# A change to a kernel

A Trainium2 kernel in raw Bass. Each change is traced through the code before it is run; then its result is given, and at the end why.

## The kernel

This version passes the check below. Parts that the changes do not touch are left out, as marked.

~~~python
from contextlib import ExitStack
import concourse.bass as bass
from concourse import mybir
F32 = mybir.dt.float32
F32R = mybir.dt.float32r
BF16 = mybir.dt.bfloat16
I32 = mybir.dt.int32
U32 = mybir.dt.uint32
U16 = mybir.dt.uint16
ACT = mybir.ActivationFunctionType
ALU = mybir.AluOpType
AX_X = mybir.AxisListType.X
P = 128
HEADS = 8
HD = 32
EPS = 1e-5
MASKED = -(2.0 ** 100)
HALF_EDGE = 8128.0
FLOOR = 1e-30
LIMIT = 2.0e17
CHUNK = 512
TILES = CHUNK // P
RING = 12
SLOTS = 3
RSQRT_GUESS = 0x5F3759DF
NEWTON = 3
WARM = 2
HALF = 2
def graph_attention(nc, x, adj, nodemask, h_target, ln1_scale, ln1_bias, Wq, bq, Wk, bk, Wv, bv, Wo, bo,
                    ln2_scale, ln2_bias, W1, W2, out):
    S, D = x.shape
    FF = W1.shape[1]
    NCH = S // CHUNK
    ST = S // P
    DC = D // P
    FC = FF // P
    GROUPS = D // P
    PER = P // HD
    PAIRS = PER // 2
    GT = GROUPS * ST
    NT = NCH * GT
    QSCALE = float(HD) ** -0.5
    LAST = NCH - 1
    ADDED = [0, 1, 3, 5, 7, 9, 11, 13]
    TAKEN = [i for i in range(ST) if i not in ADDED]
    OPS = (len(ADDED) - 1) * PAIRS
    def place(k):
        return k // GT, k % GT // ST, k % ST
    def added_through(k, pair):
        c, g, i = place(k)
        return (c * GROUPS + g) * OPS + max(ADDED.index(i) - 1, 0) * PAIRS + pair + 1
# ... lines 52 to 55 left out
    sums_saved = nc.dram_tensor("sums_saved", [HEADS, S], F32).ap()
    inverse_saved = nc.dram_tensor("inverse_saved", [HEADS, S], F32).ap()
    k_hi_saved = nc.dram_tensor("k_hi_saved", [P, GROUPS, S], F32).ap()
    k_lo_saved = nc.dram_tensor("k_lo_saved", [P, GROUPS, S], F32).ap()
    q_hi_saved = nc.dram_tensor("q_hi_saved", [P, GROUPS, S], F32).ap()
    q_lo_saved = nc.dram_tensor("q_lo_saved", [P, GROUPS, S], F32).ap()
    v_saved = nc.dram_tensor("v_saved", [P, ST, D], F32).ap()
    ht_saved = nc.dram_tensor("ht_saved", [P, ST, D], F32).ap()
    PACK = CHUNK * HEADS // P
    with ExitStack() as ctx:
        def sb(name, shape, dt, scope=ctx):
            return scope.enter_context(nc.sbuf_tensor(name, shape, dt))
        def sem(name):
            return ctx.enter_context(nc.semaphore(name))
        slot = [ctx.enter_context(nc.psum_tensor(f"slot{i}", [P, 2, CHUNK], F32)) for i in range(SLOTS)]
        acc = ctx.enter_context(nc.psum_tensor("acc", [P, 2, CHUNK], F32))
        slot4 = [s[:].rearrange("p a (b c) -> p (a b) c", c=D) for s in slot]
        acc4 = acc[:].rearrange("p a (b c) -> p (a b) c", c=D)
        VECTORS = (ln1_scale, ln1_bias, bk, bq, ln2_scale, ln2_bias, bv)
        NV = DC * len(VECTORS) + ST
# ... lines 76 to 81 left out
        nodes = sb("nodes", [P, ST], F32)
        qbias = sb("qbias", [P, GROUPS], F32)
        warm = sb("warm", [P, 1], F32)
        stats = sb("stats", [P, TILES, 6], F32)
        moments = sb("moments", [P, ST, 2], F32)
        second = sb("second", [P, TILES, 2], F32)
        second_t = sb("second_t", [P, TILES, 2], F32)
        shift = sb("shift", [P, ST, 1], F32)
        spread = sb("spread", [P, ST, 1], F32)
        newton = sb("newton", [P, TILES, 1], F32)
        rstd = sb("rstd", [P, ST, 1], F32)
        shift_t = sb("shift_t", [P, ST, 1], F32)
        spread_t = sb("spread_t", [P, ST, 1], F32)
        rstd_t = sb("rstd_t", [P, ST, 1], F32)
        largest = sb("largest", [P, 2], F32)
        largest_all = sb("largest_all", [P, 1], F32)
        largest_one = sb("largest_one", [1, 1], F32)
        flag = sb("flag", [1, 1], I32)
        row_index = sb("row_index", [P, ST], U32)
        sums = sb("sums", [P, NCH, PACK], F32)
        inverses = sb("inverses", [P, NCH, PACK], F32)
        wo = sb("wo", [P, DC, D], F32)
        gamma1_row = sb("gamma1_row", [P, D], F32)
        rest_row = sb("rest_row", [P, D], F32)
        inverse = sb("inverse", [P, GROUPS, CHUNK], F32)
        htn = sb("htn", [P, ST, D], F32)
        with ExitStack() as late:
            w1_lo = sb("w1_lo", [P, DC, FF], F32R, late)
            w2_lo = sb("w2_lo", [P, FC, D], F32R, late)
        maskT = sb("maskT", [P, 2, ST, CHUNK], BF16)
        att = ctx.enter_context(ExitStack())
        with ExitStack() as late:
            g_hi = sb("g_hi", [P, FC, CHUNK], F32R, late)
            g_lo = sb("g_lo", [P, FC, CHUNK], F32R, late)
            xr = sb("xr", [P, TILES, D], F32, late)
            out_T = sb("out_T", [P, DC, CHUNK], F32, late)
            g_full = sb("g_full", [P, 2, CHUNK], F32, late)
            result = sb("result", [P, TILES, D], F32, late)
        k_hi = sb("k_hi", [P, GROUPS, S], F32R, att)
        k_lo = sb("k_lo", [P, GROUPS, S], F32R, att)
        V = sb("V", [P, ST, D], F32, att)
        with ExitStack() as late:
            w1_hi = sb("w1_hi", [P, DC, FF], F32R, late)
            w2_hi = sb("w2_hi", [P, FC, D], F32R, late)
        q_hi, q_lo = [None, None], [None, None]
        q_hi[0] = sb("q_hi0", [P, GROUPS, CHUNK], F32R, att)
        q_lo[0] = sb("q_lo0", [P, GROUPS, CHUNK], F32R, att)
        adj_raw = sb("adj_raw", [P, 2, S], BF16, att)
        q_hi[1] = sb("q_hi1", [P, GROUPS, CHUNK], F32R, att)
        q_lo[1] = sb("q_lo1", [P, GROUPS, CHUNK], F32R, att)
        with ExitStack() as early:
            xs = sb("xs", [P, ST, D], F32, early)
            masked_beta = sb("masked_beta", [P, DC, S], F32, early)
            hsT = [sb(f"hsT{i}", [P, DC, CHUNK], F32, early) for i in range(2)]
            wk = sb("wk", [P, DC, D], F32, early)
            wv = sb("wv", [P, DC, D], F32, early)
            wq = sb("wq", [P, DC, D], F32, early)
            node_row = sb("node_row", [P, S], BF16, early)
        with ExitStack() as slow:
            logits = sb("logits", [P, 2, S // 2], F32, slow)
            turned = sb("turned", [P, ST, P], F32, slow)
            slow_q_hi = sb("slow_q_hi", [P, GROUPS, P], F32R, slow)
            slow_q_lo = sb("slow_q_lo", [P, GROUPS, P], F32R, slow)
            slow_adj = sb("slow_adj", [P, 2, S // 2], BF16, slow)
            slow_max = sb("slow_max", [P, 2], F32, slow)
            slow_sum = sb("slow_sum", [P, 2], F32, slow)
            slow_context = sb("slow_context", [P, GROUPS, P], F32, slow)
            slow_w1 = sb("slow_w1", [P, DC, FF], F32, slow)
            slow_w2 = sb("slow_w2", [P, FC, D], F32, slow)
            slow_x = sb("slow_x", [P, D], F32, slow)
            slow_y = sb("slow_y", [P, D], F32, slow)
            slow_yT = sb("slow_yT", [P, DC, P], F32, slow)
            slow_hidden = sb("slow_hidden", [P, FC, P], F32, slow)
            slow_result = sb("slow_result", [P, D], F32, slow)
            slow_gamma = sb("slow_gamma", [P, D], F32, slow)
            slow_beta = sb("slow_beta", [P, D], F32, slow)
        with ExitStack() as first_group:
            q_hi_staged = [sb(f"q_hi_staged{i}", [P, GROUPS, CHUNK], F32R, first_group) for i in range(NCH - 2)]
            q_lo_staged = [sb(f"q_lo_staged{i}", [P, GROUPS, CHUNK], F32R, first_group) for i in range(NCH - 2)]
        context = sb("context", [P, GROUPS, S], F32, att)
        with ExitStack() as late:
            yT_hi = sb("yT_hi", [P, DC, CHUNK], F32R, late)
            yT_lo = sb("yT_lo", [P, DC, CHUNK], F32R, late)
            yT = [sb(f"yT{i}", [P, DC, CHUNK], F32, late) for i in range(2)]
        probs = sb("probs", [P, RING, 2, CHUNK], F32, att)
        added_up = sb("added_up", [P, PAIRS, 2, CHUNK], F32, att)
        sums_wide = sb("sums_wide", [P, CHUNK], F32, att)
        raw = maskT[:, (LAST - 1) % 2].rearrange("p i t -> p (i t)").bitcast(F32)
        w1_raw = raw[:, 0:DC * FF].rearrange("p (c n) -> p c n", c=DC)
        w2_raw = raw[:, DC * FF:DC * FF + FC * D].rearrange("p (f d) -> p f d", f=FC)
        first = maskT[:, 1].rearrange("p i t -> p (i t)").bitcast(F32)
        bv_wide = first[:, 0:DC * P].rearrange("p (c n) -> p c n", c=DC)
        bo_row = first[:, DC * P:DC * P + D]
        x_in = [sem(f"x_in{c}") for c in range(NCH)]
        x_in_half = [sem(f"x_in_half{h}") for h in range(HALF)]
        ht_in = [sem(f"ht_in{c}") for c in range(NCH)]
        wk_in = sem("wk_in")
        wv_in = sem("wv_in")
        wq_in = sem("wq_in")
        vectors_in = sem("vectors_in")
        nodes_in = sem("nodes_in")
        columns_turned = sem("columns_turned")
        columns_made = sem("columns_made")
        node_row_in = sem("node_row_in")
        made = sem("made")
        index_made = sem("index_made")
        beta_masked = sem("beta_masked")
        nodes_made = sem("nodes_made")
        row_tested = sem("row_tested")
        q_scaled = sem("q_scaled")
        norm_x = sem("norm_x")
        centred = sem("centred")
        rectified = sem("rectified")
        norm_h = sem("norm_h")
        rooted_h = sem("rooted_h")
        normed_h = sem("normed_h")
        norm_t = sem("norm_t")
        rooted_t = sem("rooted_t")
        normed_t = sem("normed_t")
# ... lines 201 to 253 left out
        widened = sem("widened")
        gelu_full = sem("gelu_full")
        gelu_hi = sem("gelu_hi")
        gelu_lo = sem("gelu_lo")
        narrowed = sem("narrowed")
        x_again = sem("x_again")
        joined = sem("joined")
        out_turned = sem("out_turned")
        warmed = sem("warmed")
        summed = sem("summed")
        stored = sem("stored")
        largest_turned = sem("largest_turned")
# ... lines 266 to 291 left out
        def rows_of(c):
            return slice(c * TILES, (c + 1) * TILES)
        def half_of(h):
            return slice(h * TILES // HALF, (h + 1) * TILES // HALF)
        def cols_of(c):
            return slice(c * CHUNK, (c + 1) * CHUNK)
        def queries_made(c):
            return (q_hi[c], q_lo[c]) if c < 2 else (q_hi_staged[c - 2], q_lo_staged[c - 2])
        PROJECTED = (acc, slot[1], slot[2], acc)
        def packed(saved, c):
            return saved[:, cols_of(c)].rearrange("h (a b) -> h a b", b=PACK)
        def row_vector(v):
            return v.rearrange("(o d) -> o d", o=1).to_broadcast([P, D])
        def load_flag(engine, name):
            engine.wait_ge(flag_made, 2)
            engine.sem_inc(gate[name], 1)
            return engine.value_load(flag[0:1, 0:1], min_val=0, max_val=1)
        ATTENDED = {0: (1, slot4[1]), 2: (2, slot4[0]), 1: (3, acc4), 3: (4, slot4[2])}
        SECOND_A = 2 * TILES + 2
        SECOND = SECOND_A + 6
        HALF_A = 2 * TILES // HALF + 2
        HALF_STEPS = HALF_A + 6
        def source_steps(c):
            return SECOND * (c - 1) + HALF * HALF_STEPS if c else 0
        TARGET_A = 2 * TILES + 1
        TARGET = TARGET_A + 5
        LN2 = 2 * TILES + 3 + 3 * NEWTON + TILES
        SLOW_MIX = 8 + 3 * NEWTON + 5
        SPLITS = 4
        SPLIT_EVERY = 5
        SPLIT_FROM = PAIRS * NT - 46
        UG = PAIRS * ST
        UC = PAIRS * GT
        @block.sync
        def _(sp):
            def turn_mask(c, t):
                n = c * TILES + t
                sp.wait_ge(adj_in[n % 2], 16 * (n // 2 + 1))
                if c == 1 and t == 0:
                    sp.wait_ge(rest_made, 2)
                if c >= 2 and t == 0:
                    sp.wait_ge(masked, UC * (c - 1))
                if n:
                    sp.wait_ge(mask_turned[(n - 1) % 2], 16 * ((n - 1) // 2 + 1))
                sp.dma_start_transpose(maskT[:, c % 2, :, t * P:(t + 1) * P], adj_raw[:, n % 2, :]
                                       ).then_inc(mask_turned[n % 2], 16)
            def store_sums(c, g):
                G = c * GROUPS + g
                sp.wait_ge(sums_out, G + 1)
                sp.dma_start(sums_saved[g * PER:(g + 1) * PER, cols_of(c)], sums_wide[0:P:HD, :]
                             ).then_inc(sums_stored, 16)
            def pack_sums(c):
                sp.wait_ge(sums_stored, 16 * GROUPS * (c + 1))
                sp.dma_start(sums[:, c, :], packed(sums_saved, c)).then_inc(sums_in, 16)
            def spread_inverse(c):
                sp.wait_ge(inverted, c + 1)
                sp.dma_start(packed(inverse_saved, c), inverses[:, c, :]).then_inc(inverses_stored, 16)
                sp.wait_ge(inverses_stored, 16 * (c + 1))
                if c:
                    sp.wait_ge(divided, GROUPS * c)
                for g in range(GROUPS):
                    heads = inverse_saved[g * PER:(g + 1) * PER, cols_of(c)]
                    sp.dma_start(inverse[:, g, :], heads[:, None, :].to_broadcast([PER, HD, CHUNK])
                                 ).then_inc(inverses_in, 16)
            def keep_queries(c):
                sp.wait_ge(q_lo_out, GROUPS * (c + 1))
                for saved, made_at in zip((q_hi_saved, q_lo_saved), queries_made(c)):
                    sp.dma_start(saved[:, :, cols_of(c)], made_at[:].bitcast(F32)).then_inc(q_kept, 16)
            def load_queries(c):
                sp.wait_ge(scored, GT * (c - 1))
                sp.wait_ge(q_kept, 32 * NCH)
                for saved, place_of in ((q_hi_saved, q_hi), (q_lo_saved, q_lo)):
                    sp.dma_start(place_of[c % 2][:].bitcast(F32), saved[:, :, cols_of(c)]).then_inc(q_again, 16)
# ... lines 365 to 414 left out
            spread_inverse(LAST)
            def store_last(ts, ds, results):
                sp.wait_ge(summed, TILES * LAST + results)
                sp.dma_start(out_rows[:, rows_of(LAST), ds][:, ts, :], result[:, ts, ds]).then_inc(stored, 16)
            for c in range(LAST):
                for half in range(2):
                    ts = slice(half * TILES // 2, (half + 1) * TILES // 2)
                    sp.wait_ge(summed, TILES * c + (half + 1) * TILES // 2)
                    sp.dma_start(out_rows[:, rows_of(c), :][:, ts, :], result[:, ts, :]).then_inc(stored, 16)
                if c == LAST - 1:
# ... lines 425 to 432 left out
            with sp.If(general):
# ... lines 434 to 441 left out
                with sp.Fori(0, ST) as j:
# ... lines 443 to 446 left out
                    for dst, src in ((slow_q_hi, q_hi_saved), (slow_q_lo, q_lo_saved)):
                        sp.dma_start(dst[:].bitcast(F32), src[:, :, bass.ds(j * P, P)]).then_inc(slow_q_in, 16)
                    sp.dma_start(slow_x[:], x_rows[:, bass.ds(j, 1), :].rearrange("p o d -> p (o d)")
                                 ).then_inc(slow_x_in, 16)
                    sp.dma_start(slow_y[:], ht_saved[:, bass.ds(j, 1), :].rearrange("p o d -> p (o d)")
                                 ).then_inc(slow_x_in, 16)
                    sp.wait_ge(slow_summed, j + 2)
                    sp.sem_inc(gate["sp"], 1)
                    sp.dma_start(out_rows[:, bass.ds(j, 1), :].rearrange("p o d -> p (o d)"), slow_result[:]
                                 ).then_inc(slow_stored, 16)
                sp.wait_ge(slow_stored, 16 * (ST + 1))
        @block.gpsimd
        def _(pool):
            def load_adj(c, t):
                n = c * TILES + t
                if n >= 2:
                    pool.wait_ge(mask_turned[n % 2], 16 * (n // 2))
                pool.dma_start(adj_raw[:, n % 2, :], adj_rows[n]).then_inc(adj_in[n % 2], 16)
# ... lines 465 to 470 left out
            pool.dma_start(node_row[:], nodemask.rearrange("(o s) -> o s", o=1).to_broadcast([P, S])
                           ).then_inc(node_row_in, 16)
            nc.gpsimd.iota(row_index[:], pattern=[[P, ST]], base=0, channel_multiplier=1).then_inc(index_made, 1)
            pool.wait_ge(x_in[2], 16)
            load_adj(0, 0)
# ... lines 476 to 481 left out
            def add_up(c, g, i, pair):
                k = (c * GROUPS + g) * ST + i
                def at(tile):
                    return probs[:, ((k - i + tile) * PAIRS + pair) % RING]
                pool.wait_ge(exped, k * PAIRS + pair + 1)
                if i == ADDED[1]:
                    if k >= ST:
                        pool.wait_ge(closed, c * GROUPS + g)
                    nc.gpsimd.tensor_tensor(added_up[:, pair], at(ADDED[0]), at(i), ALU.add).then_inc(added, 1)
                else:
                    pool.wait_ge(added, added_through(k, pair) - PAIRS)
                    nc.gpsimd.tensor_tensor(added_up[:, pair], added_up[:, pair], at(i), ALU.add).then_inc(added, 1)
            def divide(c, g):
                pool.wait_ge(inverses_in, 16 * GROUPS * (c + 1))
                pool.wait_ge(context_out, GROUPS * c + g + 1)
                cc = context[:, g, cols_of(c)]
                nc.gpsimd.tensor_tensor(cc, cc, inverse[:, g, :], ALU.mult).then_inc(divided, 1)
            wide = [P, TILES, D]
            def make_residual(c, step):
                h = htn[:, rows_of(c), :]
                if step == 0:
                    if c == 0:
                        pool.wait_ge(rest_made, 2)
                        pool.wait_ge(ht_kept, 16)
                    nc.gpsimd.tensor_tensor(h, h, gamma1_row[:, None, :].to_broadcast(wide), ALU.mult
                                            ).then_inc(residual, 1)
                else:
                    pool.wait_ge(residual, 2 * c + 1)
                    nc.gpsimd.tensor_tensor(h, h, rest_row[:, None, :].to_broadcast(wide), ALU.add
                                            ).then_inc(residual, 1)
            for c in range(NCH):
                for g in range(GROUPS):
                    for i in ADDED[1:]:
                        for pair in range(PAIRS):
                            add_up(c, g, i, pair)
                        n = c + 1 + g
                        if i in (ADDED[4], ADDED[6]) and n < NCH and (c or g):
                            load_adj(n, 2 - 2 * g + (i == ADDED[6]))
                        elif i in (ADDED[4], ADDED[6]) and c == 0 and g == 0:
                            load_adj(1, 2 + (i == ADDED[6]))
                    if c and c < LAST:
                        divide(c - 1, g)
                    if c < LAST:
                        make_residual(c, g)
                    elif g == 0:
                        divide(c - 1, 0)
                        divide(c - 1, 1)
                        pool.wait_ge(w1_hi_made, SPLITS)
                        nc.gpsimd.tensor_tensor(w1_lo[:], w1_raw, w1_hi[:].bitcast(F32), ALU.subtract
                                                ).then_inc(w1_lo_made, 1)
            pool.wait_ge(y_lo_out, DC)
            make_residual(LAST, 0)
            make_residual(LAST, 1)
            pool.wait_ge(index_made, 1)
            pool.wait_ge(used, NT)
            pool.wait_ge(kept, 16 * 3)
            for c in range(NCH):
                if c:
                    pool.wait_ge(summed, TILES * c)
                for t in range(TILES):
                    n = c * TILES + t
                    pool.indirect_dma_start(
                        out=xr[:, t, :], out_offset=None, in_=x,
                        in_offset=bass.IndirectOffsetOnAxis(ap=row_index[:, n:n + 1], axis=0)).then_inc(x_again, 16)
            general = load_flag(pool, "pool")
            with pool.If(general):
                pool.wait_ge(slow_loaded, 16 * 7)
                with pool.Fori(0, ST) as j:
                    pool.wait_ge(slow_masked, j * (PAIRS * HEADS) + 1)
                    pool.sem_inc(gate["pool"], 1)
                    pool.dma_start(slow_adj[:].rearrange("p a s -> p (a s)"),
                                   adj_rows[bass.ds(j, 1)].rearrange("o p s -> (o p) s")).then_inc(slow_adj_in, 16)
        @block.scalar
        def _(act):
            for n, v in enumerate(VECTORS):
                act.dma_start(vec_rows[DC * n:DC * n + DC, :], v.rearrange("(g p) -> g p", p=P)
                              ).then_inc(vectors_in, 16)
            def rectify(ts):
                for t in ts:
                    nc.scalar.activation(xs[:, t, :], xs[:, t, :], ACT.Relu, bias=shift[:, t, :]
                                         ).then_inc(rectified, 1)
            def rectify_half(h):
                act.wait_ge(centred, h + 1)
                rectify(range(h * TILES // HALF, (h + 1) * TILES // HALF))
            def rectify_chunk(c):
                act.wait_ge(centred, HALF + c)
                rectify(range(c * TILES, (c + 1) * TILES))
            def root_of(ts):
                nc.scalar.activation(rstd[:, ts, :], spread[:, ts, :], ACT.Sqrt).then_inc(rooted_h, 1)
            def root_half(h):
                act.wait_ge(norm_h, HALF_A * (h + 1))
                root_of(half_of(h))
            def source_root(c):
                act.wait_ge(norm_h, source_steps(c) + SECOND_A)
                root_of(rows_of(c))
            def target_root(c):
                act.wait_ge(norm_t, TARGET * c + TARGET_A)
                nc.scalar.activation(rstd_t[:, rows_of(c), :], spread_t[:, rows_of(c), :], ACT.Sqrt
                                     ).then_inc(rooted_t, 1)
            def normalise(ts):
                for t in ts:
                    nc.scalar.activation(xs[:, t, :], xs[:, t, :], ACT.Identity, bias=shift[:, t, :],
                                         scale=rstd[:, t, :]).then_inc(normed_h, 1)
            def normalise_half(h):
                act.wait_ge(norm_h, HALF * HALF_A + 6 * (h + 1))
                normalise(range(h * TILES // HALF, (h + 1) * TILES // HALF))
            def normalise_source(c):
                act.wait_ge(norm_h, source_steps(c + 1))
                normalise(range(c * TILES, (c + 1) * TILES))
            def normalise_target(c):
                act.wait_ge(norm_t, TARGET * (c + 1))
                for t in range(c * TILES, (c + 1) * TILES):
                    nc.scalar.activation(htn[:, t, :], htn[:, t, :], ACT.Identity, bias=shift_t[:, t, :],
                                         scale=rstd_t[:, t, :]).then_inc(normed_t, 1)
            def keys_hi(c, groups=range(GROUPS)):
                for g in groups:
                    act.wait_ge(k_projected, GROUPS * c + g + 1)
                    nc.scalar.activation(k_hi[:, g, cols_of(c)], slot[1][:, g, :], ACT.Identity,
                                         bias=kbias[:, g:g + 1]).then_inc(k_hi_out, 1)
            def values_out(c):
                act.wait_ge(v_projected, c + 1)
                nc.scalar.copy(V[:, rows_of(c), :], slot4[2]).then_inc(v_out, 1)
            def target_affine(c):
                act.wait_ge(t_turned, c + 1)
                if c < 2:
                    act.wait_ge(v_projected, c + 3)
                else:
                    act.wait_ge(q_projected, GROUPS * (c - 1))
                for d in range(DC):
                    nc.scalar.activation(hsT[c % 2][:, d, :], (acc if c == 0 else slot[0])[:, d, :], ACT.Identity,
                                         bias=beta1[:, d:d + 1], scale=gamma1[:, d:d + 1]).then_inc(t_affine, 1)
            def queries_hi(c, groups=range(GROUPS)):
                for g in groups:
                    act.wait_ge(q_projected, GROUPS * c + g + 1)
                    nc.scalar.activation(queries_made(c)[0][:, g, :], PROJECTED[c][:, g, :],
                                         ACT.Identity, bias=qbias[:, g:g + 1]).then_inc(q_hi_out, 1)
            def mask_beta(c):
                if c == 0:
                    act.wait_ge(columns_made, 1)
                    act.wait_ge(row_tested, 1)
                for d in range(DC):
                    nc.scalar.activation(masked_beta[:, d, cols_of(c)], node_row[:, cols_of(c)], ACT.Identity,
                                         scale=beta1[:, d:d + 1]).then_inc(beta_masked, 1)
# ... lines 625 to 678 left out
            def exponentials(u):
                act.wait_ge(masked, u + 1)
                p = probs[:, u % RING]
                nc.scalar.activation(p, p, ACT.Exp).then_inc(exped, 1)
            def evacuate_context(G):
                c, g = G // GROUPS, G % GROUPS
                act.wait_ge(context_done, G + 1)
                if G == 0:
                    act.wait_ge(q_kept, 32 * NCH)
                nc.scalar.copy(context[:, g, cols_of(c)], acc[:, 0, :]).then_inc(context_out, 1)
            def evacuate_sums(G):
                act.wait_ge(closed, G + 1)
                if G:
                    act.wait_ge(sums_stored, 16 * G)
                nc.scalar.activation(sums_wide[:], acc[:, 1, :], ACT.Copy, bias=FLOOR).then_inc(sums_out, 1)
# ... lines 694 to 718 left out
            def y_affine(c):
                act.wait_ge(y_turned, c + 1)
                if c == 0:
                    act.wait_ge(w1_lo_made, 1)
                    act.wait_ge(kept, 16 * 3)
                if c >= 2:
                    act.wait_ge(joined, DC * (c - 1))
                for d in range(DC):
                    for dst in (yT_hi, yT[c % 2]):
                        nc.scalar.activation(dst[:, d, :], slot[2][:, d, :], ACT.Identity, bias=beta2_col[:, d:d + 1],
                                             scale=gamma2_col[:, d:d + 1]).then_inc(y_out, 1)
            def gelu(c):
                if c:
                    act.wait_ge(narrowed, DC * c)
                for f in range(FC):
                    n = c * FC + f
                    act.wait_ge(widened, n + 1)
                    if n >= 2:
                        act.wait_ge(gelu_lo, n - 1)
                    h = slot[f % 2][:, f // 2 % 2, :]
                    nc.scalar.activation(g_full[:, f % 2, :], h, ACT.Gelu_apprx_tanh).then_inc(gelu_full, 1)
                    nc.scalar.activation(g_hi[:, f, :], h, ACT.Gelu_apprx_tanh).then_inc(gelu_hi, 1)
# ... lines 741 to 773 left out
        def _(dve):
            def row_stats(src, t0, into, into0, signal, done, tiles=TILES):
                for t in range(tiles):
                    nc.vector.bn_stats(stats[:, t, :], src[:, t0 + t, :]).then_inc(signal, 1)
                dve.wait_ge(signal, done + tiles)
                for t in range(tiles):
                    nc.vector.bn_aggr(into[:, into0 + t, :], stats[:, t, :]).then_inc(signal, 1)
                dve.wait_ge(signal, done + 2 * tiles)
            def inverse_root(w, r, signal, done, tiles=TILES):
                step = newton[:, 0:tiles, :]
                nc.vector.reciprocal(r, r).then_inc(signal, 1)
                dve.wait_ge(signal, done + 1)
                nc.vector.tensor_tensor(step, r, r, ALU.mult).then_inc(signal, 1)
                dve.wait_ge(signal, done + 2)
                nc.vector.scalar_tensor_tensor(out=step, in0=w, scalar=-0.5, in1=step, op0=ALU.mult,
                                               op1=ALU.mult).then_inc(signal, 1)
                dve.wait_ge(signal, done + 3)
                nc.vector.scalar_tensor_tensor(out=r, in0=step, scalar=1.5, in1=r, op0=ALU.add, op1=ALU.mult
                                               ).then_inc(signal, 1)
                dve.wait_ge(signal, done + 4)
            def centre_rows(ts, done, tiles):
                row_stats(xs, ts.start, moments, ts.start, norm_x, done, tiles)
                nc.vector.tensor_scalar(shift[:, ts, :], moments[:, ts, 0:1], -1.0, None, ALU.mult
                                        ).then_inc(centred, 1)
            def centre_half(h):
                dve.wait_ge(x_in_half[h], 16)
                centre_rows(half_of(h), 2 * TILES // HALF * h, TILES // HALF)
            def centre(c):
                dve.wait_ge(x_in[c], 16)
                centre_rows(rows_of(c), 2 * TILES * c, TILES)
            def variances(ts, into0, base, tiles):
                dve.wait_ge(rectified, ts.stop)
                row_stats(xs, ts.start, second, into0, norm_h, base, tiles)
                nc.vector.tensor_scalar(spread[:, ts, :], moments[:, ts, 1:2], EPS, EPS * EPS, ALU.mult, ALU.add
                                        ).then_inc(norm_h, 1)
                dve.wait_ge(norm_h, base + 2 * tiles + 1)
                nc.vector.tensor_tensor(spread[:, ts, :], spread[:, ts, :], second[:, into0:into0 + tiles, 1:2], ALU.add
                                        ).then_inc(norm_h, 1)
            def scale_rows(ts, into0, base, tiles):
                inverse_root(spread[:, ts, :], rstd[:, ts, :], norm_h, base, tiles)
                nc.vector.tensor_tensor(rstd[:, ts, :], rstd[:, ts, :], nodes[:, ts][:, :, None], ALU.mult
                                        ).then_inc(norm_h, 1)
                dve.wait_ge(norm_h, base + 5)
                nc.vector.scalar_tensor_tensor(out=shift[:, ts, :], in0=second[:, into0:into0 + tiles, 0:1], scalar=-1.0,
                                               in1=rstd[:, ts, :], op0=ALU.mult, op1=ALU.mult).then_inc(norm_h, 1)
            def half_stats(h):
                variances(half_of(h), h * TILES // HALF, HALF_A * h, TILES // HALF)
            def half_scale(h):
                dve.wait_ge(rooted_h, h + 1)
                scale_rows(half_of(h), h * TILES // HALF, HALF * HALF_A + 6 * h, TILES // HALF)
            def source_stats(c):
                variances(rows_of(c), 0, source_steps(c), TILES)
            def source_scale(c):
                dve.wait_ge(rooted_h, HALF + c)
                scale_rows(rows_of(c), 0, source_steps(c) + SECOND_A, TILES)
            def target_stats(c):
                ts, base = rows_of(c), TARGET * c
                dve.wait_ge(ht_in[c], 16)
                row_stats(htn, c * TILES, second_t, 0, norm_t, base)
                nc.vector.tensor_scalar(spread_t[:, ts, :], second_t[:, :, 1:2], EPS, None, ALU.add
                                        ).then_inc(norm_t, 1)
            def target_scale(c):
                ts, base = rows_of(c), TARGET * c + TARGET_A
                dve.wait_ge(rooted_t, c + 1)
                inverse_root(spread_t[:, ts, :], rstd_t[:, ts, :], norm_t, base)
                nc.vector.scalar_tensor_tensor(out=shift_t[:, ts, :], in0=second_t[:, :, 0:1], scalar=-1.0,
                                               in1=rstd_t[:, ts, :], op0=ALU.mult, op1=ALU.mult).then_inc(norm_t, 1)
            def test_nodes():
                dve.wait_ge(node_row_in, 16)
                nc.vector.tensor_scalar(node_row[:], node_row[:], 1.0, None, ALU.is_equal).then_inc(row_tested, 1)
            def source_affine(c):
                dve.wait_ge(x_turned, c + 1)
                dve.wait_ge(beta_masked, DC * (c + 1))
                if c >= 2:
                    dve.wait_ge(v_projected, c - 1)
                for d in range(DC):
                    nc.vector.scalar_tensor_tensor(out=hsT[c % 2][:, d, :], in0=slot[0][:, d, :],
                                                   scalar=gamma1[:, d:d + 1], in1=masked_beta[:, d, cols_of(c)],
                                                   op0=ALU.mult, op1=ALU.add).then_inc(x_affine, 1)
            def keys_lo(c):
                for g in range(GROUPS):
                    dve.wait_ge(k_hi_out, GROUPS * c + g + 1)
                    nc.vector.scalar_tensor_tensor(out=k_lo[:, g, cols_of(c)], in0=slot[1][:, g, :],
                                                   scalar=kbias[:, g:g + 1], in1=k_hi[:, g, cols_of(c)].bitcast(F32),
                                                   op0=ALU.add, op1=ALU.subtract).then_inc(k_lo_out, 1)
            def queries_lo(c, groups=range(GROUPS)):
                hi, lo = queries_made(c)
                for g in groups:
                    dve.wait_ge(q_hi_out, GROUPS * c + g + 1)
                    nc.vector.scalar_tensor_tensor(out=lo[:, g, :], in0=PROJECTED[c][:, g, :],
                                                   scalar=qbias[:, g:g + 1], in1=hi[:, g, :].bitcast(F32),
                                                   op0=ALU.add, op1=ALU.subtract).then_inc(q_lo_out, 1)
            def add_rest():
                dve.wait_ge(rows_in, 16 * 3)
                nc.vector.tensor_tensor(rest_row[:], rest_row[:], bo_row, ALU.add).then_inc(rest_made, 1)
                dve.wait_ge(rest_made, 1)
                dve.wait_ge(rest_projected, 1)
                nc.vector.tensor_tensor(rest_row[:], rest_row[:], acc[:, 1, 0:D], ALU.add).then_inc(rest_made, 1)
# ... lines 872 to 877 left out
            dve.wait_ge(columns_made, 1)
            nc.vector.tensor_scalar(nodes[:], columns[:, NV - ST:NV], 1.0, None, ALU.is_equal).then_inc(nodes_made, 1)
            dve.wait_ge(nodes_made, 1)
            half_scale(0)
# ... lines 882 to 913 left out
            def invert(c):
                dve.wait_ge(sums_in, 16 * (c + 1))
                nc.vector.reciprocal(inverses[:, c, :], sums[:, c, :]).then_inc(inverted, 1)
# ... lines 917 to 937 left out
            def add_residual(c):
                n, src = ATTENDED[c]
                dve.wait_ge(attended, n)
                dve.wait_ge(residual, 2 * c + 2)
                y = htn[:, rows_of(c), :]
                nc.vector.tensor_tensor(y, src, y, ALU.add).then_inc(mixed, 1)
            va, ne, rs = spread[:, 0:TILES, :], newton[:], rstd[:, 0:TILES, :]
            def y_stats(c):
                dve.wait_ge(mixed, ATTENDED[c][0])
                row_stats(htn, c * TILES, second, 0, norm_y, c * LN2)
            def y_root(c):
                done = c * LN2 + 2 * TILES
                nc.vector.tensor_scalar(va, second[:, :, 1:2], EPS, None, ALU.add).then_inc(norm_y, 1)
                dve.wait_ge(norm_y, done + 1)
                nc.vector.tensor_scalar(rs.bitcast(I32), va.bitcast(I32), 1, None, ALU.arith_shift_right
                                        ).then_inc(norm_y, 1)
                dve.wait_ge(norm_y, done + 2)
                nc.vector.tensor_scalar(rs.bitcast(I32), rs.bitcast(I32), -1, RSQRT_GUESS, ALU.mult, ALU.add
                                        ).then_inc(norm_y, 1)
                dve.wait_ge(norm_y, done + 3)
                for k in range(NEWTON):
                    nc.vector.tensor_tensor(ne, rs, rs, ALU.mult).then_inc(norm_y, 1)
                    dve.wait_ge(norm_y, done + 4 + 3 * k)
                    nc.vector.scalar_tensor_tensor(out=ne, in0=va, scalar=-0.5, in1=ne, op0=ALU.mult, op1=ALU.mult
                                                   ).then_inc(norm_y, 1)
                    dve.wait_ge(norm_y, done + 5 + 3 * k)
                    nc.vector.scalar_tensor_tensor(out=rs, in0=ne, scalar=1.5, in1=rs, op0=ALU.add, op1=ALU.mult
                                                   ).then_inc(norm_y, 1)
                    dve.wait_ge(norm_y, done + 6 + 3 * k)
            def y_apply(c):
                for t in range(TILES):
                    y = htn[:, c * TILES + t, :]
                    nc.vector.tensor_scalar(y, y, second[:, t, 0:1], rs[:, t, :], ALU.subtract, ALU.mult
                                            ).then_inc(norm_y, 1)
            def turned_y_lo(c):
                for d in range(DC):
                    dve.wait_ge(y_out, 2 * (DC * c + d + 1))
                    nc.vector.tensor_tensor(yT_lo[:, d, :], yT[c % 2][:, d, :], yT_hi[:, d, :].bitcast(F32),
                                            ALU.subtract).then_inc(y_lo_out, 1)
            def split_gelu(c, f):
                dve.wait_ge(gelu_hi, c * FC + f + 1)
                nc.vector.tensor_tensor(g_lo[:, f, :], g_full[:, f % 2, :], g_hi[:, f, :].bitcast(F32),
                                        ALU.subtract).then_inc(gelu_lo, 1)
            def join(c):
                if c:
                    dve.wait_ge(out_turned, 2 * c)
                for d in range(DC):
                    dve.wait_ge(narrowed, DC * c + d + 1)
                    nc.vector.tensor_tensor(out_T[:, d, :], acc[:, d, :], yT[c % 2][:, d, :], ALU.add
                                            ).then_inc(joined, 1)
            def finish(c):
                dve.wait_ge(x_again, 16 * TILES * (c + 1))
                if c:
                    dve.wait_ge(stored, 32 * c)
                for t in range(TILES):
                    n = c * TILES + t
                    dve.wait_ge(out_turned, 2 * c + t // 2 + 1)
                    nc.vector.scalar_tensor_tensor(out=result[:, t, :], in0=acc4[:, t, :], scalar=nodes[:, n:n + 1],
                                                   in1=xr[:, t, :], op0=ALU.mult, op1=ALU.add).then_inc(summed, 1)
            def finish_last():
                def join_part(d, at, width):
                    ts = slice(at, at + width)
                    nc.vector.tensor_tensor(out_T[:, d, ts], acc[:, d, ts], yT[LAST % 2][:, d, ts], ALU.add
                                            ).then_inc(joined, 1)
                def result_part(t, d):
                    n, ds = LAST * TILES + t, slice(d * P, (d + 1) * P)
                    nc.vector.scalar_tensor_tensor(out=result[:, t, ds], in0=slot4[0][:, t, ds], scalar=nodes[:, n:n + 1],
                                                   in1=xr[:, t, ds], op0=ALU.mult, op1=ALU.add).then_inc(summed, 1)
                dve.wait_ge(out_turned, 2 * LAST)
                dve.wait_ge(narrowed, DC * LAST + 1)
                join_part(0, 0, CHUNK)
                dve.wait_ge(x_again, 16 * TILES * NCH)
                dve.wait_ge(stored, 32 * LAST)
                dve.wait_ge(out_turned, 2 * LAST + 1)
                for t in range(TILES):
                    result_part(t, 0)
                dve.wait_ge(narrowed, DC * NCH)
                for half in range(2):
                    join_part(1, half * CHUNK // 2, CHUNK // 2)
                for half in range(2):
                    dve.wait_ge(out_turned, 2 * LAST + 2 + half)
                    for t in range(half * TILES // 2, (half + 1) * TILES // 2):
                        result_part(t, 1)
            def split_second_weight():
                dve.wait_ge(w2_hi_made, SPLITS)
                nc.vector.tensor_tensor(w2_lo[:], w2_raw, w2_hi[:].bitcast(F32), ALU.subtract).then_inc(w2_lo_made, 1)
            def divide_last():
                dve.wait_ge(inverses_in, 16 * GROUPS * NCH)
                dve.wait_ge(context_out, GROUPS * NCH)
                for g in range(GROUPS):
                    cc = context[:, g, cols_of(LAST)]
                    nc.vector.tensor_tensor(cc, cc, inverse[:, g, :], ALU.mult).then_inc(last_divided, 1)
            def find_largest():
                dve.wait_ge(inverted, NCH)
                for n, src in enumerate((sums, inverses)):
                    nc.vector.tensor_reduce(largest[:, n:n + 1], src[:].rearrange("p c n -> p (c n)"), AX_X, ALU.max
                                            ).then_inc(largest_made, 1)
                dve.wait_ge(largest_made, 2)
                nc.vector.tensor_reduce(largest_all[:], largest[:], AX_X, ALU.max).then_inc(largest_made, 1)
            def make_flag():
                dve.wait_ge(largest_turned, 1)
                nc.vector.tensor_reduce(largest_one[:], slot[2][0:1, 0, 0:P], AX_X, ALU.max).then_inc(flag_made, 1)
                dve.wait_ge(flag_made, 1)
                nc.vector.tensor_scalar(flag[:], largest_one[:], LIMIT, None, ALU.is_gt).then_inc(flag_made, 1)
            add_residual(0)
            y_stats(0)
# ... lines 1044 to 1079 left out
            with dve.If(general):
# ... lines 1081 to 1083 left out
                with dve.Fori(0, ST) as j:
                    dve.wait_ge(slow_adj_in, j * 16 + 16)
                    dve.sem_inc(gate["dve"], 1)
                    nc.vector.tensor_scalar(slow_adj[:], slow_adj[:], 0.0, None, ALU.is_equal
                                            ).then_inc(slow_tested, 1)
                    dve.wait_ge(slow_tested, j + 1)
                    row = logits[:].rearrange("p a s -> p (a s)")
                    for h in range(HEADS):
# ... lines 1092 to 1100 left out
                        dve.wait_ge(slow_maxed, j * (2 * HEADS) + 2 * h + 1)
                        nc.vector.tensor_scalar(slow_max[:, 1:2], slow_max[:, 0:1], -1.0, None, ALU.mult
                                                ).then_inc(slow_maxed, 1)
                        dve.wait_ge(slow_exped, n + 1)
# ... lines 1105 to 1107 left out
                        dve.wait_ge(slow_scaled, j * (3 * HEADS) + 3 * h + 2)
                        nc.vector.tensor_scalar(logits[:], logits[:], slow_sum[:, 1:2], None, ALU.mult
                                                ).then_inc(slow_scaled, 1)
                    dve.wait_ge(slow_x_in, j * 32 + 32)
# ... lines 1112 to 1125 left out
                    dve.wait_ge(slow_mixed, base + 5)
                    nc.vector.tensor_scalar(sv, second[:, 0, 1:2], EPS, None, ALU.add).then_inc(slow_mixed, 1)
                    dve.wait_ge(slow_mixed, base + 6)
                    nc.vector.tensor_scalar(sr.bitcast(I32), sv.bitcast(I32), 1, None, ALU.arith_shift_right
                                           ).then_inc(slow_mixed, 1)
                    dve.wait_ge(slow_mixed, base + 7)
# ... lines 1132 to 1149 left out
                    dve.wait_ge(slow_mixed, base + 11 + 3 * NEWTON)
                    nc.vector.tensor_scalar(y, y, nodes[:, bass.ds(j, 1)], None, ALU.mult).then_inc(slow_mixed, 1)
                    dve.wait_ge(slow_mixed, base + 12 + 3 * NEWTON)
                    dve.wait_ge(slow_stored, j * 16 + 16)
# ... lines 1154 to 1159 left out
        def _(pe):
            def turn(dst, src, t0, signal, ready):
                for t in range(TILES):
                    pe.wait_ge(ready, t0 + t + 1)
                    for d in range(DC):
                        mm = pe.transpose(dst[:, d, t * P:(t + 1) * P], src[:, t0 + t, d * P:(d + 1) * P], ident[:])
                mm.then_inc(signal, 1)
            def turn_source(c):
                if c:
                    pe.wait_ge(x_affine, DC * c)
                turn(slot[0], xs, c * TILES, x_turned, normed_h)
            def turn_target(c):
                if c == 0:
                    pe.wait_ge(rest_made, 2)
                elif c == 1:
                    pe.wait_ge(x_affine, DC * NCH)
                else:
                    pe.wait_ge(t_affine, DC * c)
                turn(acc if c == 0 else slot[0], htn, c * TILES, t_turned, normed_t)
            def project(dst, w, hT, signal, ready, c, groups=range(GROUPS)):
                for g in groups:
                    for d in range(DC):
                        if g == 0:
                            pe.wait_ge(ready, DC * c + d + 1)
                        mm = pe.matmul(dst[:, g, :], w[:, d, g * P:(g + 1) * P], hT[:, d, :],
                                       start=(d == 0), stop=(d == DC - 1))
                    mm.then_inc(signal, 1)
            def keys(c):
                if c == 0:
                    pe.wait_ge(wk_in, 16)
                else:
                    pe.wait_ge(k_lo_out, GROUPS * c)
                project(slot[1], wk, hsT[c % 2], k_projected, x_affine, c)
# ... lines 1193 to 1205 left out
            def queries(c, groups=range(GROUPS)):
                if c == 0:
                    pe.wait_ge(q_scaled, 2)
                elif c == 1:
                    pe.wait_ge(k_lo_out, GROUPS * NCH)
                elif c == 2:
                    pe.wait_ge(v_out, NCH)
                else:
                    pe.wait_ge(q_lo_out, GROUPS)
                project(PROJECTED[c], wq, hsT[c % 2], q_projected, t_affine, c, groups)
            def project_rest():
                pe.wait_ge(wo_in, 16)
                pe.wait_ge(bv_spread, DC)
                for d in range(DC):
                    mm = pe.matmul(acc[:, 1, 0:D], bv_wide[:, d, :], wo[:, d, :], start=(d == 0), stop=(d == DC - 1))
                mm.then_inc(rest_projected, 1)
# ... lines 1222 to 1225 left out
            def warm_up(products):
                for n in range(products):
                    pe.matmul(acc[:, 1, :], ident[:], ident[:, None, :].to_broadcast([P, TILES, P]), start=True, stop=True)
            warm_up(WARM)
            turn_source(0)
# ... lines 1231 to 1275 left out
            def weigh(k):
                c, g, i = place(k)
                G = c * GROUPS + g
# ... lines 1279 to 1292 left out
            def sum_weights(k, half):
                c, g, i = place(k)
                G = c * GROUPS + g
# ... lines 1296 to 1305 left out
            def close(G):
                pe.wait_ge(added, OPS * (G + 1))
                for j in range(PER):
                    mm = pe.matmul(acc[HD * j:HD * j + HD, 1, :], ones[:], added_up[:, j // 2, j % 2, :],
                                   start=False, stop=True)
                mm.then_inc(closed, 1)
# ... lines 1312 to 1353 left out
            def turn_y(c):
                pe.wait_ge(norm_y, LN2 * (c + 1))
                if c:
                    pe.wait_ge(y_out, 2 * DC * c)
                if c == 2:
                    pe.wait_ge(mixed, ATTENDED[LAST][0])
                for t in range(TILES):
                    for d in range(DC):
                        mm = pe.transpose(slot[2][:, d, t * P:(t + 1) * P], htn[:, c * TILES + t, d * P:(d + 1) * P],
                                          ident[:])
                mm.then_inc(y_turned, 1)
# ... lines 1365 to 1381 left out
            def narrow_last():
                pe.wait_ge(summed, TILES * LAST)
                for d in range(DC):
                    for f in range(FC):
                        pe.wait_ge(gelu_lo, LAST * FC + f + 1)
                        ds, dst = slice(d * P, (d + 1) * P), acc[:, d, :]
                        pe.matmul(dst, w2_hi[:, f, ds], g_hi[:, f, :], start=(f == 0), stop=False)
                        pe.matmul(dst, w2_hi[:, f, ds], g_lo[:, f, :], start=False, stop=False)
                        mm = pe.matmul(dst, w2_lo[:, f, ds], g_hi[:, f, :], start=False, stop=(f == FC - 1))
                        if d == 1 and f == FC // 2:
                            pe.wait_ge(joined, DC * LAST + 1)
# ... lines 1393 to 1401 left out
            def narrow(c):
# ... lines 1403 to 1405 left out
                else:
                    pe.wait_ge(summed, TILES * c)
                for f in range(FC):
                    pe.wait_ge(gelu_lo, c * FC + f + 1)
                    for d in range(DC):
                        ds, dst = slice(d * P, (d + 1) * P), acc[:, d, :]
                        pe.matmul(dst, w2_hi[:, f, ds], g_hi[:, f, :], start=(f == 0), stop=False)
                        pe.matmul(dst, w2_hi[:, f, ds], g_lo[:, f, :], start=False, stop=False)
                        mm = pe.matmul(dst, w2_lo[:, f, ds], g_hi[:, f, :], start=False, stop=(f == FC - 1))
                        if f == FC - 1:
                            mm.then_inc(narrowed, 1)
            def turn_out(c):
                pe.wait_ge(joined, DC * (c + 1))
                for t in range(TILES):
                    for d in range(DC):
                        mm = pe.transpose(acc4[:, t, d * P:(d + 1) * P], out_T[:, d, t * P:(t + 1) * P], ident[:])
                    if t % 2:
                        mm.then_inc(out_turned, 1)
# ... lines 1424 to 1491 left out
_INS = ['x', 'adj', 'nodemask', 'L0_gnn_h_target', 'L0_gnn_ln1_scale', 'L0_gnn_ln1_bias', 'L0_gnn_Wq', 'L0_gnn_bq',
        'L0_gnn_Wk', 'L0_gnn_bk', 'L0_gnn_Wv', 'L0_gnn_bv', 'L0_gnn_Wo', 'L0_gnn_bo', 'L0_gnn_ln2_scale',
        'L0_gnn_ln2_bias', 'L0_gnn_W1', 'L0_gnn_W2']
def kernel(**inputs):
# ... lines 1496 to 1501 left out
    for name in _INS:
        a = _np.ascontiguousarray(inputs[name])
        arrays[f"in_{name}"] = a
        args.append(nc.dram_tensor(f"in_{name}", a.shape, _mybir.dt.from_np(a.dtype), kind="ExternalInput").ap())
    shape = inputs['x'].shape
    args.append(nc.dram_tensor("out_0", shape, _mybir.dt.float32, kind="ExternalOutput").ap())
# ... lines 1508 to 1511 left out
~~~

## The check

Each version is built for the chip and then run in the instruction-level simulator with its race detector on. The run must end, and the outputs must be finite and agree with the reference within bounds. A version can fail by a data race, a semaphore race, a deadlock, NaN or inf, wrong values, a read of memory that it has not written, or a refusal by the build. The simulator fills memory that was never written with NaN and refuses most reads of bytes that still belong to an earlier tile.

## Change 1, to the kernel above

~~~diff
--- before.py
+++ after.py
@@ -113,7 +113,7 @@
         with ExitStack() as late:
             g_hi = sb("g_hi", [P, FC, CHUNK], F32R, late)
             g_lo = sb("g_lo", [P, FC, CHUNK], F32R, late)
-            xr = sb("xr", [P, TILES, D], F32, late)
+            xr = sb("xr", [P, ST, D], F32, late)
             out_T = sb("out_T", [P, DC, CHUNK], F32, late)
             g_full = sb("g_full", [P, 2, CHUNK], F32, late)
             result = sb("result", [P, TILES, D], F32, late)
@@ -535,14 +535,10 @@
             pool.wait_ge(index_made, 1)
             pool.wait_ge(used, NT)
             pool.wait_ge(kept, 16 * 3)
-            for c in range(NCH):
-                if c:
-                    pool.wait_ge(summed, TILES * c)
-                for t in range(TILES):
-                    n = c * TILES + t
-                    pool.indirect_dma_start(
-                        out=xr[:, t, :], out_offset=None, in_=x,
-                        in_offset=bass.IndirectOffsetOnAxis(ap=row_index[:, n:n + 1], axis=0)).then_inc(x_again, 16)
+            for n in range(ST):
+                pool.indirect_dma_start(
+                    out=xr[:, n, :], out_offset=None, in_=x,
+                    in_offset=bass.IndirectOffsetOnAxis(ap=row_index[:, n:n + 1], axis=0)).then_inc(x_again, 16)
             general = load_flag(pool, "pool")
             with pool.If(general):
                 pool.wait_ge(slow_loaded, 16 * 7)
@@ -986,14 +982,15 @@
                     nc.vector.tensor_tensor(out_T[:, d, :], acc[:, d, :], yT[c % 2][:, d, :], ALU.add
                                             ).then_inc(joined, 1)
             def finish(c):
-                dve.wait_ge(x_again, 16 * TILES * (c + 1))
+                if c == 0:
+                    dve.wait_ge(x_again, 16 * ST)
                 if c:
                     dve.wait_ge(stored, 32 * c)
                 for t in range(TILES):
                     n = c * TILES + t
                     dve.wait_ge(out_turned, 2 * c + t // 2 + 1)
                     nc.vector.scalar_tensor_tensor(out=result[:, t, :], in0=acc4[:, t, :], scalar=nodes[:, n:n + 1],
-                                                   in1=xr[:, t, :], op0=ALU.mult, op1=ALU.add).then_inc(summed, 1)
+                                                   in1=xr[:, n, :], op0=ALU.mult, op1=ALU.add).then_inc(summed, 1)
             def finish_last():
                 def join_part(d, at, width):
                     ts = slice(at, at + width)
@@ -1002,11 +999,10 @@
                 def result_part(t, d):
                     n, ds = LAST * TILES + t, slice(d * P, (d + 1) * P)
                     nc.vector.scalar_tensor_tensor(out=result[:, t, ds], in0=slot4[0][:, t, ds], scalar=nodes[:, n:n + 1],
-                                                   in1=xr[:, t, ds], op0=ALU.mult, op1=ALU.add).then_inc(summed, 1)
+                                                   in1=xr[:, n, ds], op0=ALU.mult, op1=ALU.add).then_inc(summed, 1)
                 dve.wait_ge(out_turned, 2 * LAST)
                 dve.wait_ge(narrowed, DC * LAST + 1)
                 join_part(0, 0, CHUNK)
-                dve.wait_ge(x_again, 16 * TILES * NCH)
                 dve.wait_ge(stored, 32 * LAST)
                 dve.wait_ge(out_turned, 2 * LAST + 1)
                 for t in range(TILES):
~~~

### Trace

1. The hunks in order:
 - `xr` goes from `[P, TILES, D]` to `[P, ST, D]` F32, inside the `late` scope that also holds `g_hi`, `g_lo`, `out_T`, `g_full`, `result`.
 - Pool: the gather loop becomes `for n in range(ST)` into `xr[:, n, :]`; the wait `summed >= TILES * c` goes. Semaphore `x_again`.
 - DVE `finish`: `x_again` is waited on once, at c == 0, for `16 * ST`; the read is `xr[:, n, :]`.
 - DVE `finish_last`: the read is `xr[:, n, ds]`; its `x_again` wait goes.

2. Shapes. HEADS * HD = 256 = D, so DC = 2, GROUPS = 2, PER = 4, PAIRS = 2. `PROJECTED` and `ATTENDED` each hold four chunks, so NCH = 4, S = 2048, ST = 16, GT = 32, NT = 128. FF is not printed. `raw` is one mask buffer, 16 * 512 bf16 = 16 KiB = 4096 F32. It holds DC*FF + FC*D = 4*FF elements, so FF is at most 1024. Step 6 returns to FF.

3. Semaphore counts. The gathers increment `x_again` 16 times by 16, to 256. `finish(0)` waits for 16 * 16 = 256, the full total, so no partial count can satisfy it. `finish(1)`, `finish(2)` and `finish_last` come later on the same DVE stream, where 256 has already been seen. The old last wait was 16 * 4 * 4 = 256 too. The removed waits leave no unguarded read of `xr`.

4. Is the removed `summed` wait still needed? It protected `xr[:, t, :]` from being overwritten while chunk c-1 read it. Now tile n has its own row, written once. For n = 0, 5, 15 the index column is `row_index[:, n:n + 1]`, of a `[P, ST]` tensor, in range. `result_part` has n = 12 + t, up to 15, also in range. The wait is not needed for `xr`.

5. Where `xr` lies. The `late` scope closes before `k_hi` is allocated, so the same bytes are given out again: `late` starts at the byte where `k_hi` starts; call it 0. `k_hi` is 2*2048*4 = 16 KiB (0–16), `k_lo` 16–32, `V` 16*256*4 = 16 KiB (32–48). Next, from 48, a second `late` scope places `w1_hi` and `w2_hi`, which share bytes with `q_hi0` (48–52), `q_lo0` (52–56) and `adj_raw` (56–64).

6. FF = 1024 or smaller? With 1024, FC = 8: `w1_hi` is 2*1024*4 = 8 KiB (48–56), exactly `q_hi0` + `q_lo0`; `w2_hi` is 8*256*4 = 8 KiB (56–64), exactly `adj_raw`. That explains why `q_hi[1]`, used by the last chunk (3 % 2 = 1), is placed after `adj_raw`. `g_hi` and `g_lo` are 8*512*4 = 16 KiB each; with the old `xr` 4, `out_T` 4, `g_full` 4 and `result` 4 the old total is 48 KiB, exactly `k_hi` + `k_lo` + `V`. The weights also fill `raw` exactly. Three exact fits, and 4*D, point to 1024. With FF = 512 the new total would be 8+8+16+4+4+4 = 44 KiB and would stay below 48. The printed layout strongly favours 1024, though no line states it.

7. New layout with FF = 1024: `g_hi` 0–16, `g_lo` 16–32, `xr` 32–48, `out_T` 48–52, `g_full` 52–56, `result` 56–60. The total of 60 KiB lies far below the end of the attention tensors above, so the peak is not raised and space is no ground for a refusal.

8. `xr` over `V`: the gather now covers all of `V` instead of its first four tiles. The Pool waits `used >= NT` (128, one count per weighing tile) and `kept >= 48`. `weigh` is left out, but 128 is the number of all (c, g, i) places, so the last read of `V` tile 15 would be counted too. As for `V` being stored away first, `kept` is waited for at all its 3 * 16. This place closes.

9. `g_full` over `w1_hi`: `w1_hi[:, 0, :]` is 48–52 and `w1_hi[:, 1, :]` is 52–56. So `g_full[:, 0, :]` is `w1_hi[:, 1, 0:512]` and `g_full[:, 1, :]` is `w1_hi[:, 1, 512:1024]`. Does anything still read `w1_hi` when `gelu` writes? `gelu(0)`, f = 0, waits `widened >= 1` and then writes `g_full[:, 0, :]`. Only hidden block 0 has been widened; blocks 1 to 7, and chunks 1 to 3, still need `w1_hi` as a weight operand. `widen` is left out, but a three-product split with `w1_hi` made once (`w1_hi_made`, SPLITS) leaves no other source.

10. Is that write ordered with block 1's read? `gelu` for n = 0 has no wait on `widened >= 2`. The PE's block 1 goes to `slot[1][:, 0, :]`, another place than block 0's `slot[0][:, 0, :]`, so the four-place rotation gives PE no evident need to wait for `gelu` of block 0. PE reading `w1_hi[:, 1, 128:256]` and ScalarE writing those bytes as `g_full[:, 0, 128:256]` are then unordered. The Trainium skill's architecture overview says engines run in parallel and synchronise only through semaphores; none is printed for this pair.

11. The remaining aliases. `join(0)` writes `out_T` at 48–52, over `w1_hi[:, 0, :]`, which chunk 1's widening needs; `join` waits on `narrowed` and `out_turned` only. `finish(0)` writes `result` at 56–60, over `w2_hi[:, 0:4, :]`, which `narrow(1)` to `narrow_last` read (`w2_hi[:, f, ds]`). Even with every pair ordered, the weights would be destroyed after the first chunk and the output would be wrong.

12. Operand legality: `xr[:, n, :]` keeps partition start 0, F32 and step 1, as DMA destination and as DVE input; nothing new there.

13. Weighing: semaphores and indices are sound; the growth of `xr` by 12 KiB pushes `out_T`, `g_full` and `result` onto the live weights `w1_hi` and `w2_hi`. The first conflict met should be ScalarE's `g_full` write in `gelu(0)` against PE's reads of `w1_hi` for the next hidden blocks, unordered, which the race detector should report. Wrong values come behind that. The remaining doubt is FF, and the unseen waits in `widen`.

Verdict before the run: it fails with a data race (chance of passing: 7 in 100).

### Result

The version failed with a data race.

~~~text
RaceCondition: Single-core race (core 0)
WRITE(g_full) without proper synchronization with prior op READ(w1_hi) which is PE instruction #2769, but this WRITE is only synchronized with PE instructions through #2765.
Prior Instruction I-6773 :  PE Matmult out=[dt.float32@slot1_set:[[1024, 128], [1, 512]]] in=[dt.float32r@yT_hi_set+512:[[1024, 128], [1, 512]], dt.float32r@w1_hi_set+1152:[[2048, 128], [1, 128]]] start_tensor_calc=False stop_tensor_calc=False tile_size=(128, 128) tile_position=(0, 0) 
Current Instruction I-1509 : ACT Activation wait:S[widened]>=1 out=[dt.float32@g_full_set:[[1024, 128], [1, 512]]] in=[dt.float32@slot0_set:[[1024, 128], [1, 512]], 0, 1, 0] func=ActivationFunctionType.Gelu_apprx_tanh  update:S[gelu_full]++1
~~~

## Trying a fix

Steps 7, 9 and 10 found it: the `Gelu_apprx_tanh` write of `g_full` on ACT waits `widened` >= 1 and is synchronized with PE only through #2765, while matmul #2769 reads `w1_hi`. A repair must move the extra 12 KiB off the weights; step 11's `out_T` and `result` need that too. `probs` behind `yT` is dead.

~~~diff
--- before.py
+++ after.py
@@ -114,5 +114,4 @@
             g_hi = sb("g_hi", [P, FC, CHUNK], F32R, late)
             g_lo = sb("g_lo", [P, FC, CHUNK], F32R, late)
-            xr = sb("xr", [P, ST, D], F32, late)
             out_T = sb("out_T", [P, DC, CHUNK], F32, late)
             g_full = sb("g_full", [P, 2, CHUNK], F32, late)
@@ -164,4 +163,5 @@
             yT_lo = sb("yT_lo", [P, DC, CHUNK], F32R, late)
             yT = [sb(f"yT{i}", [P, DC, CHUNK], F32, late) for i in range(2)]
+            xr = sb("xr", [P, ST, D], F32, late)
         probs = sb("probs", [P, RING, 2, CHUNK], F32, att)
         added_up = sb("added_up", [P, PAIRS, 2, CHUNK], F32, att)
~~~

The first `late` scope shrinks to 44 KiB, inside `k_hi`, `k_lo` and `V`. `xr` takes 16 KiB after the 16 KiB of `yT_hi`, `yT_lo` and `yT`: ring slots 4 to 7 of `probs`, within its 48 KiB, so the peak stays. Their last units are 244 to 247; the Pool's waits on `exped`, `added`, `y_lo_out` and `used` should order the gathers after them. The left-out `sum_weights` and slow-path waits are the remaining risk. Chance of passing: 88 in 100.

The patched version passed the check.

The pass bears out the cause: with `xr` behind `yT`, neither the weights nor `probs` raises a race. The patch cures the fault and keeps the early gathers and the dropped waits; the patched version was not run on a chip. The forecast's "first `late` scope" is the second one: the first holds `w1_lo` and `w2_lo`. The ordering of `xr` against `sum_weights`, and against the slow-path tensors that share its new bytes, such as `slow_w2`, leaned on left-out lines; no printed line shows that the check's inputs enter the slow path.

## Why change 1 failed

A closed `late` scope gives its bytes out again, as the code's `ExitStack` blocks show, so two tensors on the same bytes that different engines use are kept apart only by semaphores. Before the change the scope ended at 48 KiB, where the weights begin, and that kept `g_full`, `out_T` and `result` off them.

A chip would be harmed: the Trainium skill's overview says engines run in parallel and synchronise only through semaphores, and `w1_hi` is overwritten while later chunks likely still need it.

The trace in hindsight. Steps 7, 9 and 10 decided it and hold; step 10 named the very pair, down to the columns and the destination. Step 6 inferred FF = 1024 from exact fits; the row of 2048 elements in the message, DC * FF, confirms it. Steps 9 and 10 leaned on the left-out `widen`; the message settles that no wait orders this pair. The second fault of step 11, `out_T` and `result` over the weights, was not run on its own. The patched version does not have it: without `xr` they lie at 32–36 and 40–44, within the old bytes of `V`.

To carry over. When a tensor grows inside a scope whose bytes are handed out again, add up the byte ranges of the tensors declared after it and see which live tensor each now covers, not only whether the grown tensor itself is safe.
